# A change to a kernel

A Trainium2 kernel in raw Bass. Each change is traced through the code before it is run; then its result is given, and at the end why.

## The inputs

From the reference program:

~~~python
kernel_name = 'mk_gnn_preln_d2_gnn_r8_6f7f41'
~~~

The reference program's inputs, by name, type and shape:

~~~text
x: float32 [6250, 96]
src: int32 [106250]
dst: int32 [106250]
edge_attr_4: float32 [106250, 4]
edge_weight: float32 [106250]
L0_gnn_W_node: float32 [96, 96]
L0_gnn_b_node: float32 [96]
L0_gnn_g_node: float32 [96]
L0_gnn_beta_node: float32 [96]
L0_gnn_W_edge: float32 [4, 96]
L0_gnn_b_edge: float32 [96]
L0_gnn_g_edge: float32 [96]
L0_gnn_beta_edge: float32 [96]
L0_gnn_W_msg: float32 [288, 96]
L0_gnn_b_msg: float32 [96]
L0_gnn_g_msg: float32 [96]
L0_gnn_beta_msg: float32 [96]
L1_gnn_W1: float32 [96, 96]
L1_gnn_b1: float32 [96]
L1_gnn_W2: float32 [96, 96]
L1_gnn_b2: float32 [96]
~~~

## The kernel

This version passes the check below. Parts that the changes do not touch are left out, as marked.

~~~python
import numpy as np
import concourse.bass as bass
from concourse import mybir
ALU = mybir.AluOpType
ACT = mybir.ActivationFunctionType
AX = mybir.AxisListType
F32 = mybir.dt.float32
BF16 = mybir.dt.bfloat16
I32 = mybir.dt.int32
ds = bass.ds
N, D, E, DE = 6250, 96, 106250, 4
EPS = 1e-5
P = 128
TQ, QC, RC = 4, 4, 4
QE = TQ * P
NCH = -(-E // (QE * QC * RC)) * RC
NQ = NCH * QC
NT = NQ * TQ
EP = NT * P
NIT = NCH // RC
GC = RC - 1
QR = QC * RC
TR = QR * TQ
CT = QC * TQ
LASTV = E - (NQ - 1) * QE
QB = NQ // 2
NCOL = NT + TR
W = 64
# ... lines 29 to 31 left out
NB, NPART = 50, 125
HB = 5
NIB = NB // (2 * HB)
HALVES = ((0, 3), (3, HB))
# ... lines 36 to 38 left out
CREDIT = QR
def nth(n):
    return n + 1 + CREDIT
class Kernel:
    pass
def allocate(nc, k):
# ... lines 45 to 52 left out
    k.xs = sb("xs", [NPART, NB, D])
    k.nfT = sb("nfT", [P, N])
    k.aggT = sb("aggT", [P, NPAD])
    k.tables = sb("tables", [NPART, NB, 2, D])
    k.gathered = sb("gathered", [P, TR, D])
    k.src_cols = sb("src_cols", [P, NCOL], I32)
    k.src_stage = sb("src_stage", [P, TR], I32)
# ... lines 60 to 69 left out
    k.w_node = sb("w_node", [P, D])
# ... lines 71 to 77 left out
    k.b_gcn = sb("b_gcn", [NPART, 2, D])
    k.b_msg_row = sb("b_msg_row", [P, D])
    k.sq_sum = sb("sq_sum", [1, D])
    k.dinv = sb("dinv", [NPART, NB])
    k.rstd = sb("rstd", [NPART, NB])
    k.shift = sb("shift", [NPART, NB])
    k.stats = sb("stats", [NPART, NB, 6])
    k.small = sb("small", [NPART, 4, NB])
    k.deg = sb("deg", [NPART, 3, NB])
    k.edge_stats = sb("edge_stats", [D, NQ, 6])
    k.node_stats = sb("node_stats", [D, 2 * NIB * 2, 6])
# ... lines 89 to 92 left out
    ring = k.gathered[:, :, :].rearrange("p t d -> p (t d)")
    hT_at = TR * D - 2 * HB * NPART
    k.hT = ring[:, hT_at:].rearrange("p (a b c) -> p a b c", a=2, b=HB)
    k.h = ring[0:NPART, hT_at - 2 * HB * D:hT_at].rearrange("p (a b c) -> p a b c", a=2, b=HB)
# ... lines 97 to 108 left out
    k.estack = view([2, QC * QE], BF16, KS)
    k.edgeT = view([2, QE])
    passes_at = at[0]
    k.drow = view([2, QC * QE], BF16)
    k.p2w = view([2 * QC, 2 * D], BF16)
# ... lines 114 to 120 left out
    k.p2_room = view([2, NB // XL * NS * D], BF16, NPART)
    at[0] = 0
    k.sumT = view([2, HB, NPART])
    k.nodeT = view([2, HB, NPART])
    k.mix_room = view([2, HB, D], parts=NPART)
    k.bank = [nc.alloc_psum_tensor(f"bank{i}", [P, 512], F32) for i in range(8)]
    k.gather_tab = nc.dram_tensor("gather_tab", [N, D], F32).ap()
    k.stash_tab = nc.dram_tensor("stash_tab", [P, NIT, CT * D], F32).ap()
# ... lines 129 to 137 left out
def named(nc, k, *names):
    for n in names:
        if n not in k.sems:
            k.sems[n] = nc.alloc_semaphore(n)
    return [k.sems[n] for n in names]
def linker(eng, sem):
    n = [0]
    def link(ins):
        n[0] += 1
        ins.then_inc(sem, 1)
        eng.wait_ge(sem, n[0])
    return link
COLUMNS = ("L0_gnn_b_node", "L0_gnn_g_node", "L0_gnn_beta_node", "L0_gnn_b_edge", "L0_gnn_g_edge",
           "L0_gnn_beta_edge", "L0_gnn_g_msg", "L0_gnn_beta_msg")
def col(k, name):
    i = COLUMNS.index(name)
    return k.cols[:, i:i + 1]
# ... lines 155 to 162 left out
def move_windows(nc, k, move):
    sems = named(nc, k, "move_link", "move_clipped", "move_stored")
    link_sem, clipped, stored = sems
    with nc.Block() as block:
        @block.vector
        def _(dve):
            link = linker(dve, link_sem)
            link(dve.tensor_scalar(k.rel_rows[:, :, :], k.rel_rows[:, :, :], float(-move), None, ALU.add))
            link(dve.tensor_scalar(k.rel_cols[:, :, :], k.rel_cols[:, :, :], float(-move), None, ALU.add))
            link(dve.tensor_scalar(k.base_all[:, :], k.base_all[:, :], float(move), None, ALU.add))
# ... lines 173 to 179 left out
def affine(dve, link, k, o, what):
    c = k.aff
    link(dve.reciprocal(c[:, o + 3:o + 4], c[:, o + 2:o + 3]))
    link(dve.tensor_tensor(c[:, o + 4:o + 5], c[:, o + 3:o + 4], col(k, f"L0_gnn_g_{what}"), ALU.mult))
    link(dve.tensor_tensor(c[:, o + 5:o + 6], c[:, o:o + 1], c[:, o + 4:o + 5], ALU.mult))
    link(dve.tensor_tensor(c[:, o + 5:o + 6], col(k, f"L0_gnn_beta_{what}"), c[:, o + 5:o + 6], ALU.subtract))
def layernorm_sums(dve, link, k):
    st = k.stats[:, :, :]
    m0, m1, v0, v1 = st[:, :, 1], st[:, :, 4], st[:, :, 2], st[:, :, 5]
    mean, half, var = k.small[:, 0, :], k.small[:, 1, :], k.small[:, 2, :]
    dve.tensor_tensor(mean, m0, m1, ALU.add)
    dve.tensor_tensor(var, v0, v1, ALU.add)
    link(dve.tensor_tensor(half, m0, m1, ALU.subtract))
    link(dve.scalar_tensor_tensor(half, half, 0.25, half, ALU.mult, ALU.mult))
    link(dve.scalar_tensor_tensor(var, var, 1.0 / D, half, ALU.mult, ALU.add))
# ... lines 195 to 197 left out
def tile_of(t, n):
    return t[:, ds(n, 1), :].rearrange("p a d -> p (a d)")
def half_turns(eng, step):
    with eng.Fori(0, NIB - 1) as it:
        for half in range(2):
            step(it * 2 + half, half, True)
    for half in range(2):
        step((NIB - 1) * 2 + half, half, False)
def normal_rows(act, k, g, half, turned, h_done):
    act.wait_ge(turned, nth(g - 2))
    for t in range(HB):
        n = g * HB + t
        ins = act.activation(k.h[:, half, t, :], tile_of(k.xs, n), ACT.Relu,
                             bias=k.shift[:, ds(n, 1)], scale=k.rstd[:, ds(n, 1)])
    ins.then_inc(h_done, 1)
def turn_rows(pe, k, bank, g, half, h_done, hT_done, turned):
    pe.wait_ge(h_done, nth(g))
    pe.wait_ge(hT_done, nth(g - 1))
    for i, (lo, hi) in enumerate(HALVES):
        for t in range(lo, hi):
            ins = pe.transpose(k.bank[bank + i][0:D, (t - lo) * NPART:(t - lo + 1) * NPART], k.h[:, half, t, :],
                               k.ident[0:NPART, 0:NPART])
    ins.then_inc(turned, 1)
def columns_out(dve, k, bank, g, half, turned, products_done, hT_done):
    dve.wait_ge(turned, nth(g))
    dve.wait_ge(products_done, nth(g - 2))
    for i, (lo, hi) in enumerate(HALVES):
        ins = dve.tensor_copy(k.hT[0:D, half, lo:hi, :].rearrange("p t n -> p (t n)"),
                              k.bank[bank + i][0:D, 0:(hi - lo) * NPART])
    ins.then_inc(hT_done, 1)
def tile_of_turn(x, g, t):
    return x[:, :, :].rearrange("p (g t) d -> p g t d", t=HB)[:, ds(g, 1), t, :].rearrange("p a d -> p (a d)")
XL = 5
SB = 4
def first_phase(nc, k, a, ring):
# ... lines 233 to 239 stand in the diff
    sems = named(nc, k, *names)
# ... lines 241 to 247 stand in the diff
    p2_stored = (p2_stored0, p2_stored1)
    x_landed = named(nc, k, *[f"x_landed{i}" for i in range(XL)])
    landed, tab_stored = (rows_landed_a, rows_landed_b), (tab_stored0, tab_stored1)
    message = MessagePass(nc, k, ring)
    stash_landed, k.stash_saved = ({c: nc.alloc_semaphore(f"stash_{name}{c}") for c in range(1, RC)}
                                   for name in ("landed", "saved"))
    NI, CI = NCH // 2, 2
    QI = CI * QC
    FW = DE * EP // P
    room = k.gathered[:, :, :].rearrange("p t d -> p (t d)")
    dst_q = room[0:QB, 0:2 * QE].bitcast(I32).rearrange("p (b e) -> p b e", b=2)
    spans = room[0:QB, 2 * QE:4 * QE].rearrange("p (b e) -> p b e", b=2)
    dst_p = room[:, 4 * QE:4 * QE + NT].bitcast(I32)
    weight_p = room[:, 4 * QE + NT:4 * QE + 2 * NT]
    span_row = k.bank[5][0:1, 0:QB]
# ... lines 263 to 265 left out
    with nc.Block() as block:
        @block.sync
        def _(sp):
# ... lines 269 to 278 left out
            early = [(k.w12[0:D, 0:D], wm[0:D, :]), (k.w12[0:D, D:2 * D], wm[D:2 * D, :]),
                     (k.w_node[0:D, :], a["L0_gnn_W_node"])]
            early += [(k.cols[:, i:i + 1], a[name].unsqueeze(1)) for i, name in enumerate(COLUMNS)]
            for dst, src in early:
                sp.dma_start(dst, src).then_inc(early_landed, 16)
            sp.dma_start(k.src_cols[:, :], a["src"]).then_inc(src_landed, 16)
# ... lines 285 to 293 left out
            late += [(k.b_gcn[:, i, :], a[name].unsqueeze(0).broadcast_to([NPART, D]))
                     for i, name in enumerate(("L1_gnn_b1", "L1_gnn_b2"))]
            for dst, src in late:
                sp.dma_start(dst, src).then_inc(weights_landed, 16)
            for i in range(NS):
                sp.wait_ge(edge_part, i + 1)
# ... lines 300 to 304 left out
            with sp.Fori(0, NIB) as it:
                for half in range(2):
                    g = it * 2 + half
                    sp.wait_ge(copied, nth(g))
                    sp.dma_start(tab[:, ds(g * HB, HB), :], k.tables[:, ds(g * HB, HB), 0, :])\
# ... lines 310 to 317 left out
            with sp.Fori(0, NI) as it:
                for c in range(CI):
                    sp.wait_ge(edge_mm, nth(it * QI + (c - 2) * QC + QC - 1))
# ... lines 321 to 325 left out
            message.sync(sp)
        @block.gpsimd
        def _(pool):
            link = linker(pool, pool_link)
            for t in (k.w12, k.w_node, k.w3, k.w3e):
# ... lines 331 to 344 left out
                link(pool.iota(k.node_of_row[r * W:(r + 1) * W, :], [[0, 1]], 0, 1, allow_small_or_imprecise_dtypes=True))
            for t in (k.ones[:, :],):
                link(pool.memset(t, 1.0))
            for t in (k.sq_sum[:, :], k.aff_lhs[:, :, :], k.aff_node[:, :], k.nfT[D:P, :]):
                link(pool.memset(t, 0.0))
            link(pool.memset(k.nfT[D:D + 1, :], 1.0))
            link(pool.memset(k.aggT[:, :], 0.0))
            pool.sem_inc(sums_cleared, 1)
            for i in range(NS - 1):
                pool.wait_ge(edge_part, i + 1)
                pool.tensor_tensor(k.w_edge[:, :], k.w_edge[:, :], k.w_edge_parts[:, i, :], ALU.subtract)\
                    .then_inc(edge_rest, 1)
                pool.tensor_tensor(k.edge_raw, k.edge_raw, k.edge_parts[:, i, :], ALU.subtract).then_inc(edge_rest, 1)
            pool.wait_ge(edge_rest, 2 * (NS - 1))
            edge_parts(k, pool.tensor_copy, NS - 1).then_inc(edge_part, 1)
# ... lines 360 to 372 stand in the diff
                pe.sem_inc(s, CREDIT)
            pe.wait_ge(consts_ready, 1)
            pe.wait_ge(span_ready, 1)
            pe.transpose(span_row, k.span[:, 0:1], k.ident[0:QB, 0:QB]).then_inc(span_turned, 1)
            pe.wait_ge(early_landed, 16 * (3 + len(COLUMNS)))
            def turn(g, half):
                turn_rows(pe, k, 0, g, half, h_done, hT_done, turned)
            def products(g, half, more):
                if more or half == 0:
                    turn(g + 1, 1 - half)
                pe.wait_ge(hT_done, nth(g))
                pe.wait_ge(copied, nth(g - 1))
                for t in range(HB):
# ... lines 386 to 401 stand in the diff
                    n = it * QI + q
                    if q % QC == 0:
                        pe.wait_ge(landed[q // QC], it * 16 + 16)
                    pe.wait_ge(edge_act, nth(n - SB))
                    pe.matmul(k.bank[q % SB][0:D, :], k.w_edge_stack[:, :],
                              k.estack[:, q // QC, (q % QC) * QE:(q % QC + 1) * QE], start=True, stop=True)\
                      .then_inc(edge_mm, 1)
            pe.wait_ge(shift_ready, 1)
            pe.matmul(k.bank[2][:, 0:D], k.aff_lhs[:, 0, :], k.w3[0:D, :], start=True, stop=True).then_inc(shift_done, 1)
            pe.wait_ge(w3e_ready, 1)
            pe.wait_ge(flag_done, 1)
            pe.wait_ge(nf_done, nth(2 * NIB - 1))
            message.tensor(pe)
        @block.scalar
        def _(act):
            for s in (h_done, copied):
                act.sem_inc(s, CREDIT)
            act.wait_ge(edge_landed, 32)
            edge_parts(k, act.copy, 0).then_inc(edge_part, 1)
            act.wait_ge(var_ready, 1)
            act.wait_ge(consts_ready, 1)
            act.activation(k.small[:, 3, :], k.small[:, 2, :], ACT.Sqrt, bias=k.eps[0:NPART, :]).then_inc(root_done, 1)
            act.wait_ge(norm_ready, 1)
            def copy_out(g, half, more):
                if more:
                    normal_rows(act, k, g + 2, half, turned, h_done)
                act.wait_ge(w12_done, nth(g))
                for b in range(-(-HB // 2)):
                    tiles = min(2, HB - 2 * b)
                    ins = act.copy(k.tables[:, ds(g * HB + 2 * b, tiles), :, :].rearrange("p a s d -> p (a s d)"),
                                   k.bank[2 + b][0:NPART, 0:tiles * 2 * D])
                ins.then_inc(copied, 1)
            for half in range(2):
                normal_rows(act, k, half, half, turned, h_done)
            half_turns(act, copy_out)
            act.wait_ge(copied, nth(2 * NIB - 1))
            act.wait_ge(parts_stored, 16 * NS)
            for i in range(XL):
                if i >= 2:
                    act.wait_ge(p2_stored[i % 2], 16 * (i // 2))
                for s, at in enumerate((0, 2, 1)):
# ... lines 443 to 446 left out
            act.sem_inc(edge_act, CREDIT)
            with act.Fori(0, NI) as it:
                for q in range(QI):
# ... lines 450 to 452 left out
                    act.activation(edge_buffer(k, q), k.bank[q % SB][0:D, :], ACT.Relu,
                                   bias=col(k, "L0_gnn_b_edge")).then_inc(edge_act, 1)
# ... lines 455 to 457 left out
            message.scalar(act)
        @block.vector
        def _(dve):
            link = linker(dve, dve_link)
            message.credit(dve)
            dve.memset(k.hT[D:P, :, :, :], 0.0).then_inc(hT_done, CREDIT)
            dve.wait_ge(dst_landed, 48)
            link(dve.tensor_copy(k.rel_rows[:, :, :], dst_q))
            link(dve.tensor_reduce(k.base_q[:, :], k.rel_rows[:, :, :], AX.X, ALU.min))
            dve.sem_inc(base_ready, 1)
            link(dve.tensor_tensor(k.rel_rows[:, :, :], k.rel_rows[:, :, :],
                                   k.base_q[:, :].unsqueeze(2).broadcast_to([QB, 2, QE]), ALU.subtract))
            link(dve.scalar_tensor_tensor(spans, k.rel_rows[:, :, :], FAR / 2, k.rel_rows[:, :, :], ALU.is_lt, ALU.mult))
            link(dve.tensor_reduce(k.span[:, 0:1], spans, AX.XY, ALU.max))
            dve.sem_inc(span_ready, 1)
            for b in range(NB):
                if b % XB == 0:
                    dve.wait_ge(x_landed[b // XB], 16)
                ins = dve.bn_stats(k.stats[:, b, :], k.xs[:, b, :])
            link(ins)
            layernorm_sums(dve, link, k)
            dve.sem_inc(var_ready, 1)
# ... lines 480 to 505 stand in the diff
                    dve.wait_ge(p2_part, NS * i + s + 1)
                    dve.tensor_tensor(rest, rest, p2_piece(k, i % 2)[:, :, at, :], ALU.subtract).then_inc(p2_rest, 1)
            dve.wait_ge(base_back, 16)
            dve.wait_ge(cols_ready, 2)
            link(dve.tensor_tensor(k.rel_cols[:, :, :], k.rel_cols[:, :, :],
                                   k.base_all[:, :].unsqueeze(2).broadcast_to([P, NQ, TQ]), ALU.subtract))
            clip_windows(dve, link, k, clipped)
            dve.wait_ge(span_turned, 1)
            link(dve.tensor_reduce(k.span[0:1, 1:2], span_row, AX.X, ALU.max))
            link(dve.tensor_scalar(k.flag[:, :], k.span[0:1, 1:2], float(W), None, ALU.is_ge))
            dve.sem_inc(flag_done, 1)
            dve.wait_ge(parts_stored, 16 * NS)
            link(dve.memset(k.edgeT[D:P, :, :], 0.0))
            link(dve.memset(k.edgeT[D:D + 1, :, :], 1.0))
            dve.sem_inc(edge_stat, CREDIT)
            with dve.Fori(0, NI) as it:
                for q in range(QI):
                    n = it * QI + q
                    dve.wait_ge(edge_act, nth(n))
                    dve.bn_stats(tile_of(k.edge_stats, n), edge_buffer(k, q)).then_inc(edge_stat, 1)
            dve.wait_ge(edge_stat, nth(NQ - 1))
            link(dve.bn_stats(k.edge_stats[:, NQ - 1, :], edge_buffer(k, NQ - 1)[:, 0:LASTV]))
# ... lines 528 to 532 left out
            dve.wait_ge(sums_cleared, 1)
# ... lines 534 to 538 left out
            link(dve.tensor_tensor(k.w3e[D:D + 1, :], k.bank[2][D:D + 1, 0:D], k.b_msg_row[D:D + 1, :], ALU.add))
            dve.sem_inc(w3e_ready, 1)
            message.vector(dve)
    end_phase(nc, sems + x_landed + message.sems)
def load_stack(sp, k, room, chunk):
    return sp.dma_start(k.estack[:, room, :], k.edge_tab[:, ds(chunk * QC * QE, QC * QE)].unsqueeze(0)
                        .broadcast_to([NS, NS * DE, QC * QE]))
# ... lines 546 to 552 left out
def gather_tiles(pool, k, c, landed):
    for t in range(c * CT, (c + 1) * CT):
        pool.indirect_dma_start(k.gathered[:, t, :], None, k.gather_tab,
                                bass.IndirectOffsetOnAxis(ap=k.src_stage[:, t:t + 1], axis=0)).then_inc(landed[c], 16)
def stash_place(n):
    return 1 + (n - NIT) % GC
def stash_uses(c):
    return sum(stash_place(n) == c for n in range(NIT))
def stash_rows(pool, k, landed, saved, staged, turns):
    def gather(n, i):
        c = stash_place(i)
        pool.tensor_copy(k.src_stage[:, c * CT:(c + 1) * CT], k.src_cols[:, ds(n * TR, CT)]).then_inc(staged, 1)
        pool.wait_ge(staged, n + 1)
        pool.sem_inc(turns, 1)
        gather_tiles(pool, k, c, landed)
    def save(n, i, times):
        c = stash_place(i)
        pool.wait_ge(landed[c], times * (16 * CT))
        pool.sem_inc(turns, 1)
        pool.dma_start(k.stash_tab[:, ds(n, 1), :].rearrange("p a w -> p (a w)"),
                       k.gathered[:, c * CT:(c + 1) * CT, :].rearrange("p t d -> p (t d)")).then_inc(saved[c], 16)
    for i in range(GC):
        gather(i, i)
        if i >= 1:
            save(i - 1, i - 1, 1)
    with pool.Fori(1, NIT // GC) as it:
        for i in range(GC):
            pool.wait_ge(saved[stash_place(i)], it * 16)
            pool.sem_inc(turns, 1)
            gather(it * GC + i, i)
            save(it * GC + i - 1, (i - 1) % GC, it + 1 if i else it)
    for n in range(NIT - NIT % GC, NIT):
# ... lines 585 to 600 stand in the diff
    for c in range(first, RC):
        act.copy(k.src_stage[:, c * CT:(c + 1) * CT], k.src_cols[:, c * CT:(c + 1) * CT]).then_inc(staged, 1)
def stage_next(act, k, it, c, ring, staged):
    act.wait_ge(ring[c], it * (16 * CT) + 16 * CT)
    act.copy(k.src_stage[:, c * CT:(c + 1) * CT], k.src_cols[:, ds((it + 1) * TR + c * CT, CT)]).then_inc(staged, 1)
def window_base(eng, k, n):
    return eng.value_load(k.base_int[0:1, ds(n, 1)], min_val=0, max_val=N)
def turns_of_quads(eng, step):
    with eng.Fori(0, NIT - 1) as it:
        step(it, False)
    step(NIT - 1, True)
class MessagePass:
    def __init__(self, nc, k, ring):
        self.k, self.ring = k, ring
        self.sems = named(nc, k, "staged", "turns", "add_done", "edge_product", "edge_relu",
                          "onehotT_done", "onehot_done", "pre_done", "relu_done", "square_done", "seg_done", "sum_done",
                 "rows_landed0", "rows_landed1", "est_landed0", "est_landed1", "p2_landed0", "p2_landed1",
                          "reloaded")
        (self.staged, self.turns, self.add_done, self.edge_product, self.edge_relu, self.onehotT_done,
# ... lines 620 to 627 stand in the diff
            for c in range(RC):
                last = it * QR + (c - 2) * QC + QC - 1
                i = it * RC + c
                sp.wait_ge(self.edge_product, nth(last))
                load_stack(sp, k, c % 2, i).then_inc(self.est_landed[c % 2], 16)
                sp.wait_ge(self.onehotT_done, nth(last))
                sp.dma_start(k.drow[:, c % 2, :], k.rel_tab[ds(i * QC, QC), :].rearrange("q e -> (q e)")
                             .unsqueeze(0).broadcast_to([P, QC * QE])).then_inc(self.rows_landed[c % 2], 16)
                if c == 0:
                    sp.wait_ge(k.stash_saved[stash_place(0)], 16)
                    sp.wait_ge(self.add_done, nth(it * QR + QC - 1 - QR))
                    sp.dma_start(k.gathered[:, 0:CT, :].rearrange("p t d -> p (t d)"),
                                 k.stash_tab[:, ds(it, 1), :].rearrange("p a w -> p (a w)")).then_inc(self.reloaded, 16)
                if c == 1:
                    for s in range(1, RC):
                        sp.wait_ge(k.stash_saved[s], stash_uses(s) * 16)
                bases = [window_base(sp, k, it * QR + c * QC + q) for q in range(QC)]
                sp.wait_ge(self.pre_done, nth(last))
                for q in range(QC):
                    slot = (c % 2) * QC + q
                    sp.dma_start(k.p2w[0:W, slot, :], k.p2_tab[ds(bases[q], W), 0:2 * D]).then_inc(self.p2_landed[c % 2], 16)
                    sp.dma_start(k.p2w[W:P, slot, 0:D], k.p2_tab[ds(bases[q], W), 2 * D:3 * D])\
                      .then_inc(self.p2_landed[c % 2], 16)
    def tensor(self, pe):
        k, ring = self.k, self.ring
        for s in (self.edge_product, self.pre_done, self.seg_done):
            pe.sem_inc(s, CREDIT)
        def edge(it, q):
            it, q = it + q // QR, q % QR
            if q % QC == 0:
                pe.wait_ge(self.est_landed[q // QC % 2], it * (16 * RC // 2) + 16 * (q // QC // 2 + 1))
            pe.wait_ge(self.edge_relu, nth(it * QR + q - 2))
            pe.matmul(k.bank[q % 2][0:D, :], k.w_edge_stack[:, :],
                      k.estack[:, q // QC % 2, (q % QC) * QE:(q % QC + 1) * QE], start=True, stop=True)\
              .then_inc(self.edge_product, 1)
        def message(it, q):
            it, q = it + q // QR, q % QR
            n = it * QR + q
            c = q // QC
            if q % QC == 0:
                pe.wait_ge(self.p2_landed[c % 2], it * (32 * QC * RC // 2) + 32 * QC * (c // 2 + 1))
            pe.wait_ge(self.edge_relu, nth(n))
            pe.wait_ge(self.onehotT_done, nth(n))
            pe.wait_ge(self.add_done, nth(n - 2))
            slot = (c % 2) * QC + q % QC
            for j in range(TQ):
                out = k.bank[2 + q % 2][:, j * D:(j + 1) * D]
# ... lines 675 to 677 left out
                ins = pe.matmul(out, k.edgeT[:, q % 2, e], k.w3e[:, :], start=False, stop=True)
            ins.then_inc(self.pre_done, 1)
        def sums(it, q):
            n = it * QR + q
# ... lines 682 to 684 left out
            for j in range(TQ):
                pe.matmul(k.bank[4 + q % 2][0:D + 2, 0:W], k.msg[:, q % 2, j, 0:D + 2], k.onehot[:, q % 2, j, :],
                          start=(j == 0), stop=(j == TQ - 1))
            for j in range(TQ):
                ins = pe.matmul(k.bank[6 + q % 2][0:1, 0:D], k.msg[:, q % 2, j, D:D + 1],
                                k.msg_sq[:, q % 2, j, :], start=(j == 0), stop=(j == TQ - 1))
            ins.then_inc(self.seg_done, 1)
        def turn(it, last):
            for q in range(1, QR if last else QR + 1):
                if not last or q + 1 < QR:
                    edge(it, q + 1)
                message(it, q)
                sums(it, q - 1)
            if last:
                sums(it, QR - 1)
        edge(0, 0)
        edge(0, 1)
        message(0, 0)
        turns_of_quads(pe, turn)
    def stage_first(self, act):
        stage_first(act, self.k, self.staged, 1)
    def scalar(self, act):
        k, ring = self.k, self.ring
        for s in (self.edge_relu, self.relu_done, self.square_done):
            act.sem_inc(s, CREDIT)
        def edge(it, q):
            it, q = it + q // QR, q % QR
            n = it * QR + q
            act.wait_ge(self.edge_product, nth(n))
            act.wait_ge(self.pre_done, nth(n - 2))
            act.activation(k.edgeT[0:D, q % 2, :], k.bank[q % 2][0:D, :], ACT.Relu,
                           bias=col(k, "L0_gnn_b_edge")).then_inc(self.edge_relu, 1)
        def turn(it, last):
            for q in range(QR):
                n = it * QR + q
                if not last or q + 1 < QR:
                    edge(it, q + 1)
                if q % QC == 0 and q // QC >= 1:
                    stage_next(act, k, it, q // QC, ring, self.staged)
                act.wait_ge(self.add_done, nth(n))
# ... lines 725 to 731 left out
    def credit(self, dve):
        for s in (self.add_done, self.onehotT_done, self.onehot_done, self.sum_done):
            dve.sem_inc(s, CREDIT)
    def vector(self, dve):
        k, ring = self.k, self.ring
        def targets_by_node(it, q):
            it, q = it + q // QR, q % QR
            n = it * QR + q
            c = q // QC
            if q % QC == 0:
                dve.wait_ge(self.rows_landed[c % 2], it * (16 * RC // 2) + 16 * (c // 2 + 1))
            dve.wait_ge(self.pre_done, nth(n - 2))
            dve.tensor_scalar(k.onehotT[:, q % 2, :], k.drow[:, c % 2, (q % QC) * QE:(q % QC + 1) * QE],
                              k.node_of_row[:, :], None, ALU.is_equal).then_inc(self.onehotT_done, 1)
        def targets_by_edge(it, q):
            it, q = it + q // QR, q % QR
            n = it * QR + q
            dve.wait_ge(self.seg_done, nth(n - 2))
            dve.tensor_copy(k.msg[:, q % 2, :, D:D + 2], k.edge_cols[:, ds(n * TQ, TQ), :])
            dve.tensor_tensor(k.onehot[:, q % 2, :, :], k.iota[:, :].unsqueeze(1).broadcast_to([P, TQ, W]),
                              k.rel_cols[:, ds(n, 1), :].rearrange("p a j -> p (a j)").unsqueeze(2)
                              .broadcast_to([P, TQ, W]), ALU.is_equal).then_inc(self.onehot_done, 1)
        def add_sums(it, q):
            n = it * QR + q
# ... lines 756 to 758 left out
            window = k.aggT[0:D + 2, ds(base, W)]
            dve.tensor_tensor(window, window, k.bank[4 + q % 2][0:D + 2, 0:W], ALU.add)
            dve.tensor_tensor(k.sq_sum[:, :], k.sq_sum[:, :], k.bank[6 + q % 2][0:1, 0:D], ALU.add)\
               .then_inc(self.sum_done, 1)
        def add_rows(it, q):
            it, q = it + q // QR, q % QR
            n = it * QR + q
            if q == 0:
                dve.wait_ge(self.reloaded, it * 16 + 16)
            elif q % QC == 0:
                dve.wait_ge(ring[q // QC], it * (16 * CT) + 16 * CT)
            dve.wait_ge(self.pre_done, nth(n))
            dve.wait_ge(self.relu_done, nth(n - 2))
            dve.tensor_tensor(k.pre[:, q % 2, :, :], k.gathered[:, q * TQ:(q + 1) * TQ, :],
                              k.bank[2 + q % 2][:, 0:TQ * D].rearrange("p (j d) -> p j d", j=TQ), ALU.add)\
               .then_inc(self.add_done, 1)
        def turn(it, last):
            for q in range(1, QR if last else QR + 1):
                if not last or q + 1 < QR:
                    targets_by_node(it, q + 1)
                add_rows(it, q)
                if not last or q + 1 < QR:
                    targets_by_edge(it, q + 1)
                add_sums(it, q - 1)
            if last:
                add_sums(it, QR - 1)
# ... lines 785 to 790 left out
def message_pass(nc, k, ring):
    message = MessagePass(nc, k, ring)
    with nc.Block() as block:
        @block.gpsimd
        def _(pool):
            message.gpsimd(pool)
        @block.sync
        def _(sp):
            message.sync(sp)
        @block.tensor
        def _(pe):
            message.tensor(pe)
        @block.scalar
        def _(act):
            message.stage_first(act)
            message.scalar(act)
        @block.vector
        def _(dve):
            message.credit(dve)
            message.vector(dve)
    end_phase(nc, message.sems)
def gcn_pass(nc, k, ring, layer=None):
    sems = named(nc, k, "staged", "turns", "onehot_done", "seg_done", "sum_done",
                 "pick_done", "own_link")
    staged, turns, onehot_done, seg_done, sum_done, pick_done, own_link = sems
    with nc.Block() as block:
        @block.gpsimd
        def _(pool):
            gather_rows(pool, k, ring, staged, seg_done, turns, 0)
        @block.scalar
        def _(act):
            stage_first(act, k, staged, 0)
            with act.Fori(0, NIT) as it:
                for c in range(RC):
                    stage_next(act, k, it, c, ring, staged)
        @block.tensor
        def _(pe):
            pe.sem_inc(seg_done, CREDIT)
            with pe.Fori(0, NIT) as it:
                for q in range(QR):
                    n = it * QR + q
                    if q % QC == 0:
                        pe.wait_ge(ring[q // QC], it * (16 * CT) + 16 * CT)
                    pe.wait_ge(onehot_done, nth(n))
                    pe.wait_ge(sum_done, nth(n - 2))
                    for j in range(TQ):
                        ins = pe.matmul(k.bank[q % 2][0:D, 0:W], k.gathered[:, q * TQ + j, :], k.onehot[:, q % 2, j, :],
                                        start=(j == 0), stop=(j == TQ - 1))
                    ins.then_inc(seg_done, 1)
        @block.vector
        def _(dve):
            for s in (sum_done, onehot_done, pick_done):
                dve.sem_inc(s, CREDIT)
            if layer is not None:
                link = linker(dve, own_link)
                own = k.tables[:, :, 0, :]
                link(dve.tensor_tensor(own, own, k.dinv[:, :].unsqueeze(2).broadcast_to([NPART, NB, D]), ALU.mult))
                link(dve.tensor_tensor(own, own, k.b_gcn[:, layer, :].unsqueeze(1).broadcast_to([NPART, NB, D]), ALU.add))
            def weights(it, q):
                n = it * QR + q
                dve.wait_ge(seg_done, nth(n - 2))
                hot = k.onehot[:, q % 2, :, :]
                dve.tensor_tensor(hot, k.iota[:, :].unsqueeze(1).broadcast_to([P, TQ, W]),
                                  k.rel_cols[:, ds(n, 1), :].rearrange("p a j -> p (a j)").unsqueeze(2)
                                  .broadcast_to([P, TQ, W]), ALU.is_equal).then_inc(pick_done, 1)
                dve.wait_ge(pick_done, nth(n))
                dve.tensor_tensor(hot, hot, k.edge_cols[:, ds(n * TQ, TQ), 1:2].broadcast_to([P, TQ, W]), ALU.mult)\
                   .then_inc(onehot_done, 1)
            def add_sums(it, q):
                n = it * QR + q
# ... lines 861 to 863 left out
                window = k.aggT[0:D, ds(base, W)]
                dve.tensor_tensor(window, window, k.bank[q % 2][0:D, 0:W], ALU.add).then_inc(sum_done, 1)
            with dve.Fori(0, NIT) as it:
                weights(it, 0)
                for q in range(QR):
                    if q + 1 < QR:
# ... lines 870 to 872 left out
def restart_ring(nc, ring):
    nc.all_engine_barrier()
    nc.gpsimd.dma_reset(range(ring[0].num, ring[-1].num + 1))
    for s in ring:
        nc.gpsimd.sem_clear(s)
    nc.all_engine_barrier()
def further_windows(nc, k, ring, run):
    wide = nc.values_load(k.flag[0:1, 0:1], min_val=0, max_val=1)
    with nc.If(wide > 0):
        with nc.Fori(1, ROUNDS):
            restart_ring(nc, ring)
            move_windows(nc, k, W)
            run(nc, k, ring)
        move_windows(nc, k, -W * (ROUNDS - 1))
def copy_sums(act, k, g, half, read, copied):
    by_tile = k.aggT[:, 0:N].rearrange("k (p b) -> k b p", b=NB)
    act.wait_ge(read, nth(g - 2))
    act.copy(k.sumT[:, half, :, :], by_tile[:, ds(g * HB, HB), :]).then_inc(copied, 1)
def clear_sums(pool, k, copied, cleared):
    pool.wait_ge(copied, nth(2 * NIB - 1))
    pool.memset(k.aggT[0:D, :], 0.0).then_inc(cleared, 1)
    pool.wait_ge(cleared, 1)
def between_phase(nc, k):
# ... lines 896 to 901 left out
    with nc.Block() as block:
# ... lines 903 to 906 left out
        def _(pe):
            pe.matmul(k.bank[0][0:D, 0:1], k.sq_sum[0:1, :], k.ones[0:1, 0:1], start=True, stop=True)\
              .then_inc(square_turned, 1)
            pe.wait_ge(maps_ready, 1)
            for i in range(2):
                ins = pe.matmul(k.bank[1][:, i * D:(i + 1) * D], k.aff_lhs[:, i, :], k.ident[0:D, 0:D],
                                start=True, stop=True)
            ins.then_inc(maps_done, 1)
            pe.sem_inc(sum_product, CREDIT)
            pe.wait_ge(maps_ready, 2)
            with pe.Fori(0, NIB) as it:
                for half in range(2):
# ... lines 919 to 922 left out
                    for t in range(HB):
                        out = k.bank[2 + half][0:NPART, t * (D + 1):(t + 1) * (D + 1)]
                        pe.matmul(out, k.sumT[:, half, t, :], k.aff_msg[:, :], start=True, stop=False)
                        ins = pe.matmul(out, k.nodeT[:, half, t, :], k.aff_node[:, :], start=False, stop=True)
                    ins.then_inc(sum_product, 1)
            table.credit_tensor(pe)
            def step(g, half, more):
                if more or half == 0:
# ... lines 931 to 933 left out
            half_turns(pe, step)
        @block.scalar
        def _(act):
            act.sem_inc(node_copied, CREDIT)
            act.sem_inc(sum_copied, CREDIT)
            act.wait_ge(var_ready, 1)
            for o in (8, 16):
                ins = act.activation(c[:, o + 2:o + 3], c[:, o + 1:o + 2], ACT.Sqrt, bias=k.eps[0:D, :])
            ins.then_inc(root_done, 1)
            with act.Fori(0, NIB) as it:
                for half in range(2):
                    g = it * 2 + half
                    copy_sums(act, k, g, half, sum_product, sum_copied)
                    act.copy(k.nodeT[:, half, :, :].rearrange("p t n -> p (t n)"),
                             k.nfT[:, ds(g * HB * NPART, HB * NPART)]).then_inc(node_copied, 1)
            act.wait_ge(deg_ready, 1)
            act.activation(k.deg[:, 1, :], k.deg[:, 0, :], ACT.Sqrt)
            act.activation(k.small[:, 3, :], k.small[:, 2, :], ACT.Sqrt, bias=k.eps[0:NPART, :]).then_inc(deg_root, 1)
            act.wait_ge(norm_ready, 1)
            act.sem_inc(table.h_done, CREDIT)
            with act.Fori(0, NIB) as it:
                for half in range(2):
                    normal_rows(act, k, it * 2 + half, half, table.turned, table.h_done)
        @block.vector
        def _(dve):
            link = linker(dve, link_sem)
            dve.bn_aggr(c[:, 8:10], k.node_stats[:, :, :].rearrange("p a b -> p (a b)"))
            link(dve.tensor_reduce(c[:, 16:17], k.aggT[0:D, 0:N], AX.X, ALU.add))
# ... lines 962 to 964 left out
            link(dve.scalar_tensor_tensor(c[:, 17:18], k.bank[0][0:D, 0:1], 1.0 / E, c[:, 22:23], ALU.mult, ALU.subtract))
# ... lines 966 to 975 left out
            dve.tensor_copy(k.aff_msg[:, 0:D], k.bank[1][:, 0:D])
            dve.tensor_copy(k.aff_msg[:, D:D + 1], k.ident[:, D + 1:D + 2])
            link(dve.tensor_copy(k.aff_node[:, 0:D], k.bank[1][:, D:2 * D]))
            dve.sem_inc(maps_ready, 1)
            dve.sem_inc(added, CREDIT)
            with dve.Fori(0, NIB) as it:
                for half in range(2):
                    g = it * 2 + half
                    dve.wait_ge(sum_product, nth(g))
                    got = k.bank[2 + half][0:NPART, 0:HB * (D + 1)].rearrange("p (t d) -> p t d", t=HB)
# ... lines 986 to 988 left out
                    dve.tensor_tensor(xt, xt, got[:, :, 0:D], ALU.add).then_inc(added, 1)
# ... lines 990 to 992 left out
            dve.wait_ge(added, nth(2 * NIB - 1))
# ... lines 994 to 1013 left out
class TableProduct:
    def __init__(self, nc, k, layer):
# ... lines 1016 to 1018 left out
        self.h_done, self.turned, self.hT_done, self.products_done, self.scaled, stored0, stored1 = self.sems
        self.stored = (stored0, stored1)
    def credit_tensor(self, pe):
        for s in (self.turned, self.products_done):
            pe.sem_inc(s, CREDIT)
    def credit_vector(self, dve):
        dve.sem_inc(self.scaled, CREDIT)
        dve.memset(self.k.hT[D:P, :, :, :], 0.0).then_inc(self.hT_done, CREDIT)
    def turn(self, pe, g, half):
        turn_rows(pe, self.k, 4, g, half, self.h_done, self.hT_done, self.turned)
    def products(self, pe, g, half):
        k = self.k
        pe.wait_ge(self.hT_done, nth(g))
        pe.wait_ge(self.scaled, nth(g - 2))
        for t in range(HB):
            ins = pe.matmul(k.bank[6 + half][0:NPART, t * D:(t + 1) * D], k.hT[:, half, t, :],
                            k.w_gcn[:, self.layer, :], start=True, stop=True)
        ins.then_inc(self.products_done, 1)
    def columns(self, dve, g, half):
        columns_out(dve, self.k, 4, g, half, self.turned, self.products_done, self.hT_done)
    def scale(self, dve, g, half):
        k = self.k
        dve.wait_ge(self.products_done, nth(g))
# ... lines 1042 to 1044 left out
    def sync(self, sp):
# ... lines 1046 to 1053 left out
        for s in self.stored:
            sp.wait_ge(s, NIB * 16)
def by_node(k, g):
    return k.dinv[:, ds(g * HB, HB)].unsqueeze(2).broadcast_to([NPART, HB, D])
def turn_sums(pe, k, g, half, copied, read, turned):
    pe.wait_ge(copied, nth(g))
    pe.wait_ge(read, nth(g - 2))
    for t in range(HB):
        ins = pe.transpose(k.bank[half][0:NPART, t * D:(t + 1) * D], k.sumT[0:D, half, t, :], k.ident[0:D, 0:D])
    ins.then_inc(turned, 1)
def mix_rows(dve, k, g, half, turned, spread, mixed):
    u = k.mix_room[:, half, :, :]
    dve.wait_ge(turned, nth(g))
# ... lines 1067 to 1069 left out
    dve.tensor_tensor(u, u, k.tables[:, ds(g * HB, HB), 0, :], ALU.add).then_inc(mixed, 1)
def second_table_phase(nc, k):
# ... lines 1072 to 1074 left out
    with nc.Block() as block:
# ... lines 1076 to 1079 left out
        def _(pe):
            pe.sem_inc(sum_turned, CREDIT)
# ... lines 1082 to 1093 left out
        def _(act):
            for s in (sum_copied, table.h_done):
                act.sem_inc(s, CREDIT)
            def rows(g, half):
                act.wait_ge(mixed, nth(g))
                act.wait_ge(table.turned, nth(g - 2))
# ... lines 1100 to 1110 left out
        def _(dve):
            for s in (spread, mixed):
                dve.sem_inc(s, CREDIT)
# ... lines 1114 to 1131 left out
def output_phase(nc, k, out):
# ... lines 1133 to 1136 left out
    with nc.Block() as block:
        @block.scalar
        def _(act):
            act.sem_inc(sum_copied, CREDIT)
# ... lines 1141 to 1144 left out
        def _(pe):
            pe.sem_inc(sum_turned, CREDIT)
# ... lines 1147 to 1150 left out
        def _(dve):
            for s in (spread, mixed, out_done):
                dve.sem_inc(s, CREDIT)
# ... lines 1154 to 1163 left out
        def _(sp):
            with sp.Fori(0, NIB) as it:
                for half in range(2):
                    g = it * 2 + half
                    sp.wait_ge(out_done, nth(g))
                    sp.dma_start(rows[:, ds(g * HB, HB), :], k.xs[:, ds(g * HB, HB), :]).then_inc(stored[half], 16)
            sp.wait_ge(stored0, NIB * 16)
            sp.wait_ge(stored1, NIB * 16)
def gnn_kernel(nc, a, out):
# ... lines 1173 to 1175 left out
    rings = [[nc.alloc_semaphore(f"{name}_landed{c}") for c in range(RC)] for name in ("message", "first", "second")]
# ... lines 1177 to 1208 left out
~~~

## The check

Each version is built for the chip and then run in the instruction-level simulator with its race detector on. The run must end, and the outputs must be finite and agree with the reference within bounds. A version can fail by a data race, a semaphore race, a deadlock, NaN or inf, wrong values, a read of memory that it has not written, or a refusal by the build. The simulator fills memory that was never written with NaN and refuses most reads of bytes that still belong to an earlier tile.

## Change 1, to the kernel above

~~~diff
--- before.py
+++ after.py
@@ -233,7 +233,7 @@
     names = ("cleared", "consts_ready", "sums_cleared", "pool_link", "dve_link", "dst_landed", "src_landed",
              "edge_landed", "early_landed", "weights_landed", "base_ready", "base_stored", "base_back", "span_ready",
              "span_turned", "clipped", "rel_stored", "var_ready", "root_done", "norm_ready", "h_done", "turned",
-             "hT_done", "w12_done", "products_done", "copied", "nf_done", "tab_stored0", "tab_stored1", "edge_part", "edge_rest",
+             "hT_done", "w12_done", "hT_kept", "products_done", "copied", "nf_done", "tab_stored0", "tab_stored1", "edge_part", "edge_rest",
              "parts_stored", "stack_ready", "flag_done", "rows_landed_a", "rows_landed_b", "edge_mm", "edge_act", "edge_stat",
              "edge_var", "edge_root", "shift_ready", "shift_done", "w3e_ready", "buffers_ready",
              "p2_part", "p2_rest", "p2_stored0", "p2_stored1", "cols_ready", "stash_turns", "stash_staged")
@@ -241,7 +241,7 @@
     (cleared, consts_ready, sums_cleared, pool_link, dve_link, dst_landed, src_landed,
      edge_landed, early_landed, weights_landed, base_ready, base_stored, base_back, span_ready,
      span_turned, clipped, rel_stored, var_ready, root_done, norm_ready, h_done, turned,
-     hT_done, w12_done, products_done, copied, nf_done, tab_stored0, tab_stored1, edge_part, edge_rest,
+     hT_done, w12_done, hT_kept, products_done, copied, nf_done, tab_stored0, tab_stored1, edge_part, edge_rest,
      parts_stored, stack_ready, flag_done, rows_landed_a, rows_landed_b, edge_mm, edge_act, edge_stat,
      edge_var, edge_root, shift_ready, shift_done, w3e_ready, buffers_ready,
      p2_part, p2_rest, p2_stored0, p2_stored1, cols_ready, stash_turns, stash_staged) = sems
@@ -360,13 +360,19 @@
             pool.wait_ge(src_landed, 16)
             for s in tab_stored:
                 pool.wait_ge(s, 16 * NIB)
-            pool.wait_ge(products_done, nth(2 * NIB - 1))
-            stash_rows(pool, k, stash_landed, k.stash_saved, stash_staged, stash_turns)
-            for c in range(1, RC):
+            pool.wait_ge(w12_done, nth(2 * NIB - 1))
+            pool.wait_ge(hT_kept, nth(2 * NIB - 1))
+            save_last = stash_rows(pool, k, stash_landed, k.stash_saved, stash_staged, stash_turns)
+            for c in range(1, GC):
                 pool.tensor_copy(k.src_stage[:, c * CT:(c + 1) * CT], k.src_cols[:, c * CT:(c + 1) * CT])\
-                    .then_inc(message.staged, 1)
-            pool.wait_ge(message.staged, GC)
-            message.gpsimd(pool)
+                    .then_inc(stash_staged, 1)
+            pool.wait_ge(stash_staged, NIT + GC - 1)
+            pool.sem_inc(message.staged, GC)
+            def rest_of_stash():
+                save_last()
+                pool.tensor_copy(k.src_stage[:, GC * CT:TR], k.src_cols[:, GC * CT:TR]).then_inc(stash_staged, 1)
+                pool.wait_ge(stash_staged, NIT + GC)
+            message.gpsimd(pool, rest_of_stash)
         @block.tensor
         def _(pe):
             for s in (turned, w12_done, products_done):
@@ -386,16 +392,20 @@
                     ins = pe.matmul(k.bank[2 + t // 2][0:NPART, (t % 2) * 2 * D:(t % 2 + 1) * 2 * D],
                                     k.hT[:, half, t, :], k.w12[:, :], start=True, stop=True)
                 ins.then_inc(w12_done, 1)
-                pe.wait_ge(nf_done, nth(g - 1))
-                for i, (lo, hi) in enumerate(HALVES):
-                    ins = pe.matmul(k.bank[6 + i][0:D, 0:(hi - lo) * NPART], k.w_node[:, :],
-                                    k.hT[:, half, lo:hi, :].rearrange("p t n -> p (t n)"), start=True, stop=True)
-                ins.then_inc(products_done, 1)
             turn(0, 0)
             half_turns(pe, products)
+            pe.wait_ge(hT_kept, nth(2 * NIB - 1))
+            with pe.Fori(0, NIB) as it:
+                for half in range(2):
+                    g = it * 2 + half
+                    pe.wait_ge(nf_done, nth(g - 2))
+                    for i, (lo, hi) in enumerate(HALVES):
+                        ins = pe.matmul(k.bank[(0, 6)[half] + i][0:D, 0:(hi - lo) * NPART], k.w_node[:, :],
+                                        k.aggT[:, ds((g * HB + lo) * NPART, (hi - lo) * NPART)], start=True, stop=True)
+                    ins.then_inc(products_done, 1)
             pe.sem_inc(edge_mm, CREDIT)
             pe.wait_ge(stack_ready, 16 * NS * NS)
-            pe.wait_ge(hT_done, nth(2 * NIB - 1))
+            pe.wait_ge(nf_done, nth(2 * NIB - 1))
             pe.wait_ge(copied, nth(2 * NIB - 1))
             with pe.Fori(0, NI) as it:
                 for q in range(QI):
@@ -480,26 +490,38 @@
             dve.wait_ge(root_done, 1)
             layernorm_map(dve, link, k)
             dve.sem_inc(norm_ready, 1)
-            dve.sem_inc(nf_done, CREDIT)
+            for s in (nf_done, hT_kept):
+                dve.sem_inc(s, CREDIT)
             dve.wait_ge(early_landed, 16 * (3 + len(COLUMNS)))
             dve.wait_ge(consts_ready, 1)
-            def nodes(g, half, more):
-                if more or half == 0:
-                    columns_out(dve, k, 0, g + 1, 1 - half, turned, products_done, hT_done)
-                dve.wait_ge(products_done, nth(g))
-                for i, (lo, hi) in enumerate(HALVES):
-                    w = (hi - lo) * NPART
-                    ins = dve.tensor_scalar(k.nfT[0:D, ds((g * HB + lo) * NPART, w)], k.bank[6 + i][0:D, 0:w],
-                                            col(k, "L0_gnn_b_node"), 0.0, ALU.add, ALU.max)
-                ins.then_inc(nf_done, 1)
-                dve.wait_ge(nf_done, nth(g))
-                for i, (lo, hi) in enumerate(HALVES):
-                    dve.bn_stats(tile_of(k.node_stats, g * 2 + i),
-                                 k.nfT[0:D, ds((g * HB + lo) * NPART, (hi - lo) * NPART)])
-            columns_out(dve, k, 0, 0, 0, turned, products_done, hT_done)
+            def columns(g, half):
+                columns_out(dve, k, 0, g, half, turned, w12_done, hT_done)
+                dve.wait_ge(hT_done, nth(g))
+                dve.tensor_copy(k.aggT[0:D, ds(g * HB * NPART, HB * NPART)],
+                                k.hT[0:D, half, :, :].rearrange("p t n -> p (t n)")).then_inc(hT_kept, 1)
+            dve.wait_ge(sums_cleared, 1)
+            columns(0, 0)
             dve.wait_ge(edge_rest, 2)
             edge_parts(k, dve.tensor_copy, 1).then_inc(edge_part, 1)
-            half_turns(dve, nodes)
+            columns(1, 1)
+            with dve.Fori(1, NIB) as it:
+                for half in range(2):
+                    columns(it * 2 + half, half)
+            with dve.Fori(0, NIB) as it:
+                for half in range(2):
+                    g = it * 2 + half
+                    dve.wait_ge(products_done, nth(g))
+                    for i, (lo, hi) in enumerate(HALVES):
+                        w = (hi - lo) * NPART
+                        ins = dve.tensor_scalar(k.nfT[0:D, ds((g * HB + lo) * NPART, w)],
+                                                k.bank[(0, 6)[half] + i][0:D, 0:w],
+                                                col(k, "L0_gnn_b_node"), 0.0, ALU.add, ALU.max)
+                    ins.then_inc(nf_done, 1)
+                    dve.wait_ge(nf_done, nth(g))
+                    for i, (lo, hi) in enumerate(HALVES):
+                        dve.bn_stats(tile_of(k.node_stats, g * 2 + i),
+                                     k.nfT[0:D, ds((g * HB + lo) * NPART, (hi - lo) * NPART)])
+            link(dve.memset(k.aggT[0:D, :], 0.0))
             for i in range(XL):
                 rest = k.tables[:, i * XB:(i + 1) * XB, 1, :]
                 for s, at in ((0, 0), (1, 2)):
@@ -585,16 +607,26 @@
         pool.wait_ge(saved[stash_place(n)], n // GC * 16)
         gather(n, n)
         save(n - 1, n - 1, (n - 1) // GC + 1)
-    save(NIT - 1, NIT - 1, (NIT - 1) // GC + 1)
-    for c in range(1, RC):
+    for c in range(1, GC):
         pool.wait_ge(saved[c], stash_uses(c) * 16)
-def gather_rows(pool, k, ring, staged, used, turns, first):
-    with pool.Fori(0, NIT) as it:
+    def save_last():
+        save(NIT - 1, NIT - 1, (NIT - 1) // GC + 1)
+        pool.wait_ge(saved[GC], stash_uses(GC) * 16)
+    return save_last
+def gather_rows(pool, k, ring, staged, used, turns, first, before_last=None):
+    def chunk(it, c):
+        pool.wait_ge(staged, it * (RC - first) + c - first + 1)
+        pool.wait_ge(used, nth(it * QR + c * QC + QC - 1 - QR))
+        pool.sem_inc(turns, 1)
+        gather_tiles(pool, k, c, ring)
+    if before_last:
         for c in range(first, RC):
-            pool.wait_ge(staged, it * (RC - first) + c - first + 1)
-            pool.wait_ge(used, nth(it * QR + c * QC + QC - 1 - QR))
-            pool.sem_inc(turns, 1)
-            gather_tiles(pool, k, c, ring)
+            if c == RC - 1:
+                before_last()
+            chunk(0, c)
+    with pool.Fori(1 if before_last else 0, NIT) as it:
+        for c in range(first, RC):
+            chunk(it, c)
     for c in range(first, RC):
         pool.wait_ge(ring[c], NIT * 16 * CT)
 def stage_first(act, k, staged, first):
@@ -620,8 +652,8 @@
          self.onehot_done, self.pre_done, self.relu_done, self.square_done, self.seg_done, self.sum_done) = self.sems[0:12]
         self.rows_landed, self.est_landed, self.p2_landed = self.sems[12:14], self.sems[14:16], self.sems[16:18]
         self.reloaded = self.sems[18]
-    def gpsimd(self, pool):
-        gather_rows(pool, self.k, self.ring, self.staged, self.add_done, self.turns, 1)
+    def gpsimd(self, pool, before_last=None):
+        gather_rows(pool, self.k, self.ring, self.staged, self.add_done, self.turns, 1, before_last)
     def sync(self, sp):
         k, ring = self.k, self.ring
         with sp.Fori(0, NIT) as it:
~~~

### Trace

1. Hunks in order.
 - Names: one new semaphore, `hT_kept`, in both lists.
 - gpsimd: the wait on `products_done` becomes waits on `w12_done` and `hT_kept`. `stash_rows` returns `save_last`. `src_stage` chunks 1 and 2 are staged on `stash_staged`, `message.staged` gets `sem_inc(…, GC)`, and chunk 3 moves into `rest_of_stash`.
 - tensor: the node product leaves `products` for its own loop, reading `aggT`, with banks 0,1 or 6,7. The later `hT_done` wait becomes `nf_done`.
 - vector: `columns` copies `hT` into `aggT[0:D]`, the nf work gets its own loop, and `aggT[0:D]` is zeroed again.
 - stash/gather: the last save is deferred, and the first trip of `gather_rows` is peeled when `before_last` is given.
 - `MessagePass.gpsimd` passes the callback through.

2. Constants: 106250/8192 rounds up to 13, so NCH = 52, NQ = 208, NIT = 13, GC = 3, TR = 64, CT = 16, NIB = 5, CREDIT = 16 and nth(n) = n+17. `hT_kept` is in both lists at the same position, after `w12_done`, so the unpacking matches. `end_phase(nc, sems + ...)` covers it.

3. `hT_kept` count: the credit is 16. `columns(0,0)`, `columns(1,1)` and `Fori(1, NIB)` with it = 1..4 give g = 2..9, ten increments, total 26. Both consumers wait for nth(9) = 26. Closed.

4. Is `hT[half]` overwritten while still read? `columns_out` for g waits for `w12_done` nth(g-2). The w12 matmul is now the only PE reader of `hT`. The other reader is the vector copy to `aggT` at g-2. Between it and the write at g, the vector engine issues the copies of g-1 and waits for `hT_done` nth(g-1). The Trainium skill gives VectorE a strict FIFO queue, and says that the next op does not start until the pipe empties when held; the wait on a later op's completion closes this WAR.

5. Is the copy into `aggT` a stale same-engine read? The skill warns that the DRAIN does not make a same-engine read-after-write safe. `dve.wait_ge(hT_done, nth(g))` stands between the write and the read, and the increment sits on the second half's copy. Closed.

6. Who wrote `aggT` rows D:P before the matmul takes all 128 partitions? Pool: `link(pool.memset(k.aggT[:, :], 0.0))`, then `sums_cleared`. The vector engine now waits for `sums_cleared` before `columns(0, 0)`, and PE waits for `hT_kept` 26, so the zeros are ordered transitively. `w_node` is in Pool's clearing loop and `early_landed` covers its rows 0:D. No NaN enters K rows 96..127. The Pool memset also precedes the vector writes to rows 0:D.

7. Does the earlier `sums_cleared` wait close a cycle? Pool's printed work before it is linked memsets and iotas. Its `edge_part` waits come after. Lines 331 to 344 are left out, and no printed wait there depends on the vector engine. After `columns(0,0)`, the `edge_rest` wait is at the same place as before. No cycle is visible.

8. PE/vector/scalar pipeline: `turn(g+1)` waits for `hT_done` nth(g), given by `columns(g)`, which waits for `turned` nth(g) and `w12_done` nth(g-2).
 - g=0: turn(0), columns(0), turn(1), w12(0).
 - g=2: `columns` needs w12(0).
 - g=9: needs w12(7).
 The scalar engine's `normal_rows(g+2)` waits for `turned` nth(g), and w12 for `copied` nth(g-1). Every edge points back.

9. Node loop: g=0 writes banks 0,1 and waits for nth(-2) = 15, met by credit 16. Bank 0,1's last vector reads, `columns(9)`, precede `hT_kept` 26. g=1 writes banks 6,7. g=2 reuses 0,1 after `nf_done` nth(0), attached to the last `tensor_scalar` that read them. g=9 reuses 6,7 after nth(7). Widths are 375 and 250 fp32, inside a bank. The vector engine waits for `products_done` nth(g), credited by PE and raised ten times. Scalar may still read banks 2 to 4, which are disjoint. The edge loop then uses banks 0 to 3, after `nf_done` nth(9) = 26 and `copied` 26. The dropped `hT_done` wait is implied by `hT_kept`.

10. Is the moving operand `k.aggT[:, ds(...)]` at a loop-register offset legal on PE? Printed PE instructions elsewhere use static operands, and `between_phase` even copies `nfT` into `nodeT` first, there for the stationary operand. Here it is the moving operand, one contiguous run of at most 375 fp32, 4-byte aligned. The skill sets a limit of 512 columns and element alignment, and does not forbid a register-held start. The largest column end is 45*125+625 = 6250 = N; NPAD is not printed, but `aggT[:, 0:N]` is read elsewhere. This stays the main unknown.

11. Are the values the same? Columns g*625 + t*125 + p match those the `nfT` write uses, so the product equals the old one from `hT`.

12. The second clearing: `link(dve.memset(k.aggT[0:D, :], 0.0))` follows the wait for `products_done` nth(9), so PE has finished reading. Sums later add on the same engine after that link. Rows 96 and 97 keep Pool's zeros.

13. Ring room. h spans floats 3934..4893 and hT 4894..6143, so both lie in chunks 2 and 3. Pool's `w12_done` 26 implies that all transposes and PE reads of hT are done, and `hT_kept` 26 that the vector copies are. The old wait additionally implied only `nf_done(8)`, which does not touch this room. `dst_q` and `spans` are read earlier on the vector queue. Closed.

14. Stash. Places: n=0 gives 3, n=1 gives 1, n=2 gives 2, n=12 gives 3. Uses: 4, 4, 5. The tail gathers n=12 after saved[3] ≥ 64, then saves 11 from place 2 with times 4. `for c in range(1, GC)` waits for saved[1] and saved[2] ≥ 64, so chunks 1 and 2 are free. `save_last` waits for landed[3] ≥ 5*256, then saved[3] ≥ 80. Chunk 3 is not regathered before that, because `before_last()` runs ahead of `chunk(0, 3)`.

15. Staging counts: `stash_staged` is 13 after the gathers, 15 after two copies, and the wait is NIT+GC-1 = 15. Chunk 3's copy makes 16 and the wait is 16. Its columns 48:64 were last read by gather n=12, complete at landed[3] ≥ 1280.

16. `message.staged` is 3 before chunk 3 is staged: can that let a stale index through? Only Pool consumes it. `chunk(0,3)` is behind the stash wait of 16, so the early count does no harm. Can scalar increments mix in? `stage_next` for c=1 needs ring[1] ≥ 256, after Pool's increment of 3, so waits 1, 2, 3 are already met by Pool's own. Trip 1 waits for 4, 5, 6, given by scalar in order; trip 12 for 37..39.

17. Does deferral deadlock SP? At it=0, c=1, SP waits for saved[3] ≥ 80. Pool first issues chunks 1 and 2, waiting for nth(-9) = 8 and nth(-5) = 12, met by `message.credit`. `save_last` needs only DMA completions. The reload of row 0 needs saved[3] ≥ 16, long met, and row 12 is read after the c==1 waits. Closed.

18. Other callers: `message_pass` and `gcn_pass` leave `before_last` as None, so `Fori(0, NIT)` runs `chunk` as before. Final ring waits stay at 13*256.

19. Weighing: no ordering or count fault follows from the printed lines. The riskiest new access is PE's read of `aggT` in all 128 partitions at a register offset; its data is ordered by `pe.wait_ge(hT_kept, nth(2 * NIB - 1))` behind `dve.wait_ge(sums_cleared, 1)`. What remains is the build's view of that operand, with little against it. The forecast is a pass.

Verdict before the run: it passes the check (chance of passing: 82 in 100).

### Result

The version passed the check.

## Why change 1 passed

A near version failed with a semaphore race:

~~~text
SemaphoreRace: Pool (I-1278) waits for semaphore $170 staged >= 3, which can be met by Activation (I-3107) (incremented it to 3) and also by Pool (I-1275) (incremented it to 4): on hardware the wait may pass after either.
~~~

From that version to this one:

~~~diff
--- before.py
+++ after.py
@@ -366,10 +366,11 @@
             for c in range(1, GC):
                 pool.tensor_copy(k.src_stage[:, c * CT:(c + 1) * CT], k.src_cols[:, c * CT:(c + 1) * CT])\
-                    .then_inc(message.staged, 1)
-            pool.wait_ge(message.staged, GC - 1)
+                    .then_inc(stash_staged, 1)
+            pool.wait_ge(stash_staged, NIT + GC - 1)
+            pool.sem_inc(message.staged, GC)
             def rest_of_stash():
                 save_last()
-                pool.tensor_copy(k.src_stage[:, GC * CT:TR], k.src_cols[:, GC * CT:TR]).then_inc(message.staged, 1)
-                pool.wait_ge(message.staged, GC)
+                pool.tensor_copy(k.src_stage[:, GC * CT:TR], k.src_cols[:, GC * CT:TR]).then_inc(stash_staged, 1)
+                pool.wait_ge(stash_staged, NIT + GC)
             message.gpsimd(pool, rest_of_stash)
         @block.tensor
~~~

The easiest place to break was the staging of chunk 3, now deferred until gathers of the message pass are already running. In `rest_of_stash` Pool copies `src_cols[:, GC * CT:TR]` into `src_stage` and must know that copy is complete before `gather_tiles` reads it. Meanwhile `chunk(0, 1)` may have landed, and then Activation's `stage_next` raises `message.staged` too.

In the near version Pool's copies of chunks 1 and 2 brought `staged` to 2. The next increment could be Activation's for chunk 1 (the message: "incremented it to 3") or Pool's chunk 3 copy ("to 4"). The message names the fault: either can meet the wait, since neither increment is ordered after the other or after the wait. I-1278 is either the removed `pool.wait_ge(message.staged, GC)` or the wait in `chunk(0, 3)`, which also asks for 3; the message does not say which.

Here the copies count on `stash_staged`, which in the printed lines Pool alone raises: 13 gathers, then 15, then 16 for `pool.wait_ge(stash_staged, NIT + GC)`. `pool.sem_inc(message.staged, GC)` comes before any message gather, so the waits for 1, 2 and 3 are met before Activation can add anything; Activation supplies the later awaited values, 4 to 39 (its 39 increments take the count on to 42). Chunk 3's real order is the `stash_staged` wait ahead of `chunk(0, 3)`. Reuse of its rows is held by `pool.wait_ge(saved[GC], stash_uses(GC) * 16)`, 80.

The trace in hindsight. Steps 15 and 16 decided it: the first counts `stash_staged` to 16, the second asks outright whether scalar increments can mix into `message.staged` and closes it by the early increment of 3. Steps 14 and 17 close the deferred save. Step 19 ranked another access as riskiest; the near run shows that the staging count was a real risk as well. The pass settles step 10's doubt for this build and simulator only, and nothing on a chip (not run). Steps 7 and 10 rested partly on unprinted lines or values.

To carry over. When part of a staging sequence is deferred past the point where a second engine starts raising the same semaphore, recount which engine can supply each awaited value, and check that each increment which the wait for the deferred copy does not count is ordered after that wait or after the increments it counts; a semaphore only its own engine raises is one way to get this.
